# Routing-score computation moved from its own block into the first chunk of the expert MLP block

A Trainium2 kernel in raw Bass, reviewed for correctness before it was run.

## The reference

~~~python
import numpy as np
import jax
import jax.numpy as jnp
def _softmax(x, axis=-1):
    return jax.nn.softmax(x, axis=axis)
def _gelu(x):
    return jax.nn.gelu(x, approximate=True)
def _silu(x):
    return jax.nn.silu(x)
def _sigmoid(x):
    return jax.nn.sigmoid(x)
def _layernorm(x, axis=-1, eps=1e-05):
    m = jnp.mean(x, axis=axis, keepdims=True)
    v = jnp.var(x, axis=axis, keepdims=True)
    return (x - m) / jnp.sqrt(v + eps)
def _scatter_add(tgt, idx, src, axis=0):
    return tgt.at[idx].add(src)
def _segment_sum(src, seg, n):
    return jax.ops.segment_sum(src, seg, n)
kernel_name = 'mk_sandwich_d1_jaxref_r8_6ab9f4'
def setup_inputs(seed: int=0):
    np.random.seed(seed)
    _w = jnp.asarray
    def _L0_attn_setup():
        import jax, jax.numpy as jnp
        import numpy as np
        DIM = 128
        HEADS = 16
        HEAD_DIM = DIM // HEADS
        K = 13
        NS = K // 2
        SCALE = HEAD_DIM ** (-0.5)
        key = jax.random.key(seed)
        ks = jax.random.split(key, 5)
        B, L = (2, 512)
        x = jax.random.normal(ks[0], (B, L, DIM), jnp.float32)
        qkv_w = jax.random.normal(ks[1], (3 * DIM, DIM), jnp.float32) * 0.02
        qkv_b = jnp.zeros((3 * DIM,), jnp.float32)
        rpb = jax.random.normal(ks[2], (HEADS, 2 * K - 1), jnp.float32) * 0.02
        proj_w = jax.random.normal(ks[3], (DIM, DIM), jnp.float32) * 0.02
        proj_b = jnp.zeros((DIM,), jnp.float32)
        return dict(x=x, qkv_w=qkv_w, qkv_b=qkv_b, rpb=rpb, proj_w=proj_w, proj_b=proj_b)
    _L0_attn_in = _L0_attn_setup()
    def _L0_ffn_setup():
        import jax, jax.numpy as jnp
        import numpy as np
        E, D, TOP_K = (8, 128, 2)
        EPS_NORM, EPS_COS = (1e-12, 1e-08)
        def _l2norm(v, eps):
            return v / jnp.maximum(jnp.linalg.norm(v, axis=-1, keepdims=True), eps)
        def _mlp(x, gw, uw, dw):
            return jax.nn.silu(x @ gw.T) * (x @ uw.T) @ dw.T
        key = jax.random.key(seed)
        ks = jax.random.split(key, 12)
        B, S, H, F_ = (2, 256, 128, 256)
        G = E * D
        w = lambda k, shp: jax.random.normal(k, shp, dtype=jnp.float32) * 0.02
        return {'hidden_states': jax.random.normal(ks[0], (B, S, H), dtype=jnp.float32), 'gru_w_ih': w(ks[1], (3 * G, H)), 'gru_w_hh': w(ks[2], (3 * G, G)), 'expr_w': w(ks[3], (G, H)), 'ctx_w': w(ks[4], (G, H)), 'ctx_b': jnp.zeros((G,), dtype=jnp.float32), 'gate_w': w(ks[5], (E, F_, H)), 'up_w': w(ks[6], (E, F_, H)), 'down_w': w(ks[7], (E, H, F_)), 'shared_gate_w': w(ks[8], (F_, H)), 'shared_up_w': w(ks[9], (F_, H)), 'shared_down_w': w(ks[10], (H, F_))}
    _L0_ffn_in = _L0_ffn_setup()
    _d = {'L0_attn_x': _L0_attn_in['x'], 'L0_attn_qkv_w': _L0_attn_in['qkv_w'], 'L0_attn_qkv_b': _L0_attn_in['qkv_b'], 'L0_attn_rpb': _L0_attn_in['rpb'], 'L0_attn_proj_w': _L0_attn_in['proj_w'], 'L0_attn_proj_b': _L0_attn_in['proj_b'], 'L0_ffn_gru_w_ih': _L0_ffn_in['gru_w_ih'], 'L0_ffn_gru_w_hh': _L0_ffn_in['gru_w_hh'], 'L0_ffn_expr_w': _L0_ffn_in['expr_w'], 'L0_ffn_ctx_w': _L0_ffn_in['ctx_w'], 'L0_ffn_ctx_b': _L0_ffn_in['ctx_b'], 'L0_ffn_gate_w': _L0_ffn_in['gate_w'], 'L0_ffn_up_w': _L0_ffn_in['up_w'], 'L0_ffn_down_w': _L0_ffn_in['down_w'], 'L0_ffn_shared_gate_w': _L0_ffn_in['shared_gate_w'], 'L0_ffn_shared_up_w': _L0_ffn_in['shared_up_w'], 'L0_ffn_shared_down_w': _L0_ffn_in['shared_down_w']}
    _x0 = _d['L0_attn_x']
    _d['L0_attn_x'] = jax.random.normal(jax.random.fold_in(jax.random.key(seed), 1), (8, 512, 128), dtype=_x0.dtype)
    del _x0
    return _d
def reference(L0_attn_x, L0_attn_qkv_w, L0_attn_qkv_b, L0_attn_rpb, L0_attn_proj_w, L0_attn_proj_b, L0_ffn_gru_w_ih, L0_ffn_gru_w_hh, L0_ffn_expr_w, L0_ffn_ctx_w, L0_ffn_ctx_b, L0_ffn_gate_w, L0_ffn_up_w, L0_ffn_down_w, L0_ffn_shared_gate_w, L0_ffn_shared_up_w, L0_ffn_shared_down_w):
    def _L0_attn_ref(x, qkv_w, qkv_b, rpb, proj_w, proj_b):
        import jax, jax.numpy as jnp
        import numpy as np
        DIM = 128
        HEADS = 16
        HEAD_DIM = DIM // HEADS
        K = 13
        NS = K // 2
        SCALE = HEAD_DIM ** (-0.5)
        B, L, C = x.shape
        qkv = (x @ qkv_w.T + qkv_b).reshape(B, L, 3, HEADS, HEAD_DIM).transpose(2, 0, 3, 1, 4)
        q, k, v = (qkv[0] * SCALE, qkv[1], qkv[2])
        i = jnp.arange(L)
        ni = jnp.clip(i - NS, 0, L - K)
        pi = NS + jnp.where(i < NS, NS - i, 0) + jnp.where(i + NS >= L, L - i - 1 - NS, 0)
        j = jnp.arange(K)
        nbr = ni[:, None] + j[None, :]
        bidx = pi[:, None] + j[None, :]
        kg = k[:, :, nbr, :]
        vg = v[:, :, nbr, :]
        attn = jnp.einsum('bhld,bhlkd->bhlk', q, kg) + rpb[:, bidx][None]
        attn = jax.nn.softmax(attn, axis=-1)
        out = jnp.einsum('bhlk,bhlkd->bhld', attn, vg)
        out = out.transpose(0, 2, 1, 3).reshape(B, L, C)
        return out @ proj_w.T + proj_b
    def _L0_ffn_ref(hidden_states, gru_w_ih, gru_w_hh, expr_w, ctx_w, ctx_b, gate_w, up_w, down_w, shared_gate_w, shared_up_w, shared_down_w):
        import jax, jax.numpy as jnp
        import numpy as np
        E, D, TOP_K = (8, 128, 2)
        EPS_NORM, EPS_COS = (1e-12, 1e-08)
        def _l2norm(v, eps):
            return v / jnp.maximum(jnp.linalg.norm(v, axis=-1, keepdims=True), eps)
        def _mlp(x, gw, uw, dw):
            return jax.nn.silu(x @ gw.T) * (x @ uw.T) @ dw.T
        B, S, H = hidden_states.shape
        h0 = hidden_states.mean(axis=1) @ ctx_w.T + ctx_b
        xw = hidden_states @ gru_w_ih.T
        def step(h, xw_t):
            hw = h @ gru_w_hh.T
            xr, xz, xn = jnp.split(xw_t, 3, axis=-1)
            hr, hz, hnn = jnp.split(hw, 3, axis=-1)
            r = jax.nn.sigmoid(xr + hr)
            z = jax.nn.sigmoid(xz + hz)
            n = jnp.tanh(xn + r * hnn)
            h_new = (1.0 - z) * n + z * h
            return (h_new, h_new)
        _, hs = jax.lax.scan(step, h0, jnp.swapaxes(xw, 0, 1))
        routing = jnp.swapaxes(hs, 0, 1).reshape(B, S, E, D)
        routing = _l2norm(routing, EPS_NORM)
        expr = (hidden_states @ expr_w.T).reshape(B, S, E, D)
        gram = jnp.einsum('bsed,bsfd->bsef', routing, routing)
        diff = gram - jnp.eye(E, dtype=routing.dtype)
        diff_n = _l2norm(diff, EPS_NORM)
        penalty = jnp.mean(jnp.sum(diff_n ** 2, axis=(-2, -1)))
        num = jnp.sum(expr * routing, axis=-1)
        den = jnp.maximum(jnp.linalg.norm(expr, axis=-1), EPS_COS) * jnp.maximum(jnp.linalg.norm(routing, axis=-1), EPS_COS)
        cos_dist = 1.0 - num / den
        scores = (cos_dist * (1.0 + penalty)).reshape(B * S, E)
        top_v, top_i = jax.lax.top_k(scores, TOP_K)
        mult = jax.nn.softmax(top_v, axis=-1)
        onehot = jax.nn.one_hot(top_i, E, dtype=mult.dtype)
        cw = jnp.einsum('tk,tke->te', mult, onehot)
        xf = hidden_states.reshape(B * S, H)
        out = jnp.zeros_like(xf)
        for e in range(E):
            out = out + cw[:, e:e + 1] * _mlp(xf, gate_w[e], up_w[e], down_w[e])
        moe = out.reshape(B, S, H)
        shared = jax.lax.stop_gradient(_mlp(hidden_states, shared_gate_w, shared_up_w, shared_down_w))
        return moe + shared
    x = L0_attn_x
    x = x + _layernorm(_L0_attn_ref(_layernorm(x, axis=-1), L0_attn_qkv_w, L0_attn_qkv_b, L0_attn_rpb, L0_attn_proj_w, L0_attn_proj_b), axis=-1)
    x = x + _layernorm(_L0_ffn_ref(_layernorm(x, axis=-1), L0_ffn_gru_w_ih, L0_ffn_gru_w_hh, L0_ffn_expr_w, L0_ffn_ctx_w, L0_ffn_ctx_b, L0_ffn_gate_w, L0_ffn_up_w, L0_ffn_down_w, L0_ffn_shared_gate_w, L0_ffn_shared_up_w, L0_ffn_shared_down_w), axis=-1)
    return x
_drawn_inputs = setup_inputs
def setup_inputs(seed=0):
    import zlib
    import numpy as np
    out = dict(_drawn_inputs(seed))
    spreads = {'L0_attn_qkv_b': (0.0, 0.1), 'L0_attn_proj_b': (0.0, 0.1), 'L0_ffn_ctx_b': (0.0, 2.0)}
    factors = {'L0_attn_rpb': 6.176, 'L0_ffn_ctx_w': 13.885}
    for name, (base, spread) in spreads.items():
        noise = np.random.default_rng([zlib.crc32(name.encode()), seed]).standard_normal(out[name].shape)
        drawn = base * np.exp(spread * noise) if base else spread * noise
        out[name] = jnp.asarray(drawn.astype(out[name].dtype))
    for name, factor in factors.items():
        out[name] = (out[name] * factor).astype(out[name].dtype)
    return out
~~~

## The kernel before

This version passed the check below.

Parts that the change does not touch are left out, as marked.

~~~python
from contextlib import ExitStack
import concourse.bass as bass
from concourse import mybir
F32 = mybir.dt.float32
F16 = mybir.dt.float16
U32 = mybir.dt.uint32
ALU = mybir.AluOpType
ACT = mybir.ActivationFunctionType
AX_X = mybir.AxisListType.X
RMAX = bass.bass_isa.ReduceOp.max
RADD = bass.bass_isa.ReduceOp.add
P = 128
BANK = 512
def sandwich(nc, x, qkv_w, qkv_b, rpb, proj_w, proj_b, w_ih, w_hh, expr_w, ctx_w, ctx_b,
             gate_w, up_w, down_w, sgate_w, sup_w, sdown_w, out):
    B, L, C = x.shape
    HEADS = rpb.shape[0]
    K = (rpb.shape[1] + 1) // 2
    NS = K // 2
    HD = C // HEADS
    QSCALE = float(HD) ** -0.5
    TOK = B * L
    TPS = L // P
    G = w_hh.shape[1]
    GM = G // P
    CH = GM
    NEXP = gate_w.shape[0]
    FF = gate_w.shape[1]
    FC = FF // P
    NE = NEXP + 1
    SP_T = P // B
    NT = TOK // P
    HALF = CH // 2
    WIN = K * HEADS
    EPS = 1e-5
    assert C == P and B * 4 == 32 and G == NEXP * P and GM == 8
    x2_dram = nc.dram_tensor("x2_scratch", (B, L, C), F32, kind="Internal").ap()
    hs_dram = nc.dram_tensor("hs_scratch", (L, P, CH * B), F32, kind="Internal").ap()
    ctx = ExitStack()
    with ctx:
        def sb(name, shape, dt=F32):
            return ctx.enter_context(nc.sbuf_tensor(name, shape, dt))
        def sem(name):
            return ctx.enter_context(nc.semaphore(name))
        psum = ctx.enter_context(nc.psum_tensor("psum", [P, 8, BANK], F32))
# ... lines 46 to 97 left out
        with nc.Block() as block:
            @block.sync
            def _(sp):
# ... lines 101 to 112 left out
                sp.dma_start(qkv_bias[:, :], qkv_b.rearrange("(n p) -> p n", p=P),
                             allow_slow_non_contiguous=True).then_inc(in_ready, 16)
                sp.dma_start(ctx_bias[:, :], ctx_b.rearrange("(c p) -> p c", p=P),
                             allow_slow_non_contiguous=True).then_inc(in_ready, 16)
                for t in range(TPS):
                    lo, hi = (NS if t == 0 else 0), (P - NS if t == TPS - 1 else P)
# ... lines 119 to 121 left out
                for n in range(NS):
                    for row, t, col in ((n, 0, 2 * NS - n), (P - NS + n, TPS - 1, NS - 1 - n)):
                        sp.dma_start(bias_win[row:row + 1, t, :, :], rpb[:, col:col + K].unsqueeze(0)).then_inc(bias_in, 16)
                sp.wait_ge(in_ready, 16 * (3 + B))
            @block.gpsimd
            def _(pool):
                nc.gpsimd.memset(ident[:, :], 0.0).then_inc(zeroed, 1)
                nc.gpsimd.memset(spread[:, :, :], 0.0).then_inc(zeroed, 1)
                nc.gpsimd.memset(head_of[:, :], 1.0).then_inc(zeroed, 1)
                nc.gpsimd.memset(eps[:, :], EPS)
                pool.wait_ge(zeroed, 3)
                nc.gpsimd.affine_select(out=ident[:, :], in_=ident[:, :], compare_op=ALU.not_equal, fill=1.0,
                                        base=0, pattern=[[-1, P]], channel_multiplier=1).then_inc(consts, 1)
                sv = spread[:, :, :].rearrange("p j (h d) -> p j h d", h=HEADS)
                nc.gpsimd.affine_select(out=sv, in_=sv, compare_op=ALU.not_equal, fill=1.0, base=0,
                                        pattern=[[-HEADS, P // HEADS], [-1, HEADS], [0, HD]],
                                        channel_multiplier=1).then_inc(consts, 1)
                nc.gpsimd.affine_select(out=head_of[:, :], in_=head_of[:, :], compare_op=ALU.is_ge, fill=0.0,
                                        base=0, pattern=[[-HD, HEADS]], channel_multiplier=1).then_inc(consts, 1)
                pool.wait_ge(consts, 3)
                nc.gpsimd.affine_select(out=head_of[:, :], in_=head_of[:, :], compare_op=ALU.is_ge, fill=0.0,
                                        base=HD - 1, pattern=[[HD, HEADS]], channel_multiplier=-1).then_inc(consts, 1)
            @block.tensor
            def _(pe):
# ... lines 146 to 225 left out
        T_BANK, PROJ_BANK, PT_BANK = 3, 6, 7
# ... lines 227 to 251 left out
        with nc.Block() as block:
# ... lines 253 to 269 left out
            def _(dve):
                def step(c):
# ... lines 272 to 284 left out
                    if has_c:
                        dve.wait_ge(proj_ps, c + 1)
                        nc.vector.tensor_tensor(att, psum[:, PROJ_BANK, :].rearrange("p (t c) -> p t c", t=TPS),
                                                proj_bias[:, :].unsqueeze(1).to_broadcast([P, TPS, C]),
                                                ALU.add).then_inc(proj_read, 1)
                    if has_v:
                        dve.wait_ge(qkv_done, 3 * v + 3)
# ... lines 292 to 306 left out
                    if has_c:
                        dve.drain()
                        nc.vector.tensor_tensor(x2, att, x_all[:, bass.ds(c * TPS, TPS), :], ALU.add).then_inc(x2_done, 1)
                    value_product(8)
                    if has_c:
# ... lines 312 to 315 left out
                    if has_s:
# ... lines 317 to 324 left out
                        nc.vector.tensor_tensor(scores, scores, top[:, :, :].unsqueeze(2).to_broadcast([P, TPS, K, HEADS]),
                                                ALU.subtract).then_inc(shifted, 1)
                    value_product(9)
                    if has_c:
# ... lines 329 to 358 left out
                dve.drain()
                nc.vector.tensor_reduce(w_top[:, :], w_max[:, :], axis=AX_X, op=ALU.max).then_inc(top_row, 1)
                dve.wait_ge(top_all, 1)
                nc.vector.tensor_scalar(w_all[:, :], w_all[:, :], 2.0 ** -100, None, ALU.max)
# ... lines 363 to 367 left out
            @block.gpsimd
            def _(pool):
                with pool.Fori(0, B) as b:
                    pool.wait_ge(qkv_done, 3 * b + 2)
                    for j in pooled:
                        for q_of, k_of in window_ops(j):
                            last = nc.gpsimd.tensor_tensor(q_of(att_prod[:, j, :]), q_of(qT), k_of(kT), ALU.mult)
                        last.then_inc(qk_pool, 1)
                pool.wait_ge(top_row, 1)
                nc.gpsimd.partition_all_reduce(w_all[:, :], w_top[:, :], P, RMAX).then_inc(top_all, 1)
            @block.scalar
            def _(act):
                def roots(k, n):
                    act.wait_ge(norm_var[k], n)
                    nc.scalar.activation(std[:, k, :], mv[:, k, :, 1], ACT.Sqrt, bias=eps[:, 0:1]).then_inc(norm_std[k], 1)
                def step(c):
                    s = c + 2
# ... lines 385 to 398 left out
                    if present(s):
                        act.wait_ge(shifted, s + 1)
                        nc.scalar.activation(probs, scores, ACT.Exp).then_inc(exps, 1)
                    if present(c):
                        act.wait_ge(xn2T_ps, c + 1)
                        dst = xn2T[:, :].rearrange("p (t b) -> p t b", b=B)[:, :, bass.ds(c, 1)]
                        nc.scalar.copy(dst, psum[:, T_BANK, :].unsqueeze(2)).then_inc(xn2T_done, 1)
                    if present(s):
                        act.wait_ge(pT_ps, s + 1)
# ... lines 408 to 412 left out
            def _(pe):
                def step(c):
                    s, v = c + 2, c + 1
                    has_s, has_v = present(s), present(v)
                    def project_in(n):
                        if has_s:
                            nc.tensor.matmul(psum[:, T_BANK, :], wqp[:, n * P:(n + 1) * P], xnT,
                                             start=True, stop=True).then_inc(qkv_ps, 1)
                    def score(j):
                        if j in pooled:
                            pe.wait_ge(qk_pool, len(pooled) * s + pooled.index(j) + 1)
# ... lines 424 to 431 left out
                    def spread_key(j):
                        if has_v:
                            half, rows = (0, P) if j < P // HEADS else (1, WIN - P)
                            nc.tensor.matmul(psum[:, j % 3, :], spread[0:rows, j % (P // HEADS), :], pT[half][0:rows, :],
                                             start=True, stop=True).then_inc(spread_ps, 1)
                    def project(j):
                        if has_v:
# ... lines 439 to 504 left out
        with nc.Block() as block:
# ... lines 506 to 550 left out
            def _(dve):
# ... lines 552 to 557 left out
                with dve.Fori(0, GM // 2) as i:
                    for q in range(2):
                        for g in range(3):
                            dve.wait_ge(rec_hi, 6 * i + 3 * q + g + 4)
                            hi, lo = (w_hh_s[:, s, q, :, g, bass.ds(i * 32, 32)] for s in range(2))
                            nc.vector.scalar_tensor_tensor(lo, in_groups(g), scale_f[:, 0:1], hi,
                                                           ALU.mult, ALU.subtract).then_inc(rec_lo, 1)
        HB = HALF * B
        NSHIFT = NEXP // 2 + 1
        WRAP = NEXP + NSHIFT - 1
# ... lines 568 to 646 left out
        with nc.Block() as block:
            @block.gpsimd
            def _(pool):
                nc.gpsimd.memset(h_parts[:, :, :, :], 0.0).then_inc(cleared, 1)
                nc.gpsimd.memset(x_parts[:, L + 1, :], 0.0)
                nc.gpsimd.memset(x_parts[:, L, :], 0.0)
                nc.gpsimd.memset(history[:, :, :, :, :], 0.0)
                nc.gpsimd.memset(x_tile[:, :], 0.0)
                nc.gpsimd.tensor_copy(ident_16[:, :], ident[:, :])
                pool.wait_ge(h0_top, 1)
                nc.gpsimd.partition_all_reduce(h_all[:, :], w_top[:, :], P, RMAX).then_inc(h0_all, 1)
            @block.scalar
            def _(act):
# ... lines 660 to 663 left out
            def _(dve):
                nc.vector.tensor_reduce(x_mean[:, :], xn2T[:, :].rearrange("p (t b) -> p b t", b=B), axis=AX_X, op=ALU.add)
                dve.drain()
                nc.vector.tensor_scalar(x_mean[:, :], x_mean[:, :], 1.0 / L, None, ALU.mult).then_inc(mean_done, 1)
                dve.wait_ge(h0_ps, 1)
                dve.wait_ge(cleared, 1)
# ... lines 670 to 673 left out
                nc.vector.tensor_reduce(w_top[:, :], h_full[:, 0, :], axis=AX_X, op=ALU.max,
                                        apply_absolute_value=True).then_inc(h0_top, 1)
                dve.wait_ge(h0_all, 1)
                nc.vector.tensor_scalar(h_all[:, :], h_all[:, :], 1.0, None, ALU.max)
# ... lines 678 to 708 left out
        with nc.Block() as block:
            PAIRS = SP_T // 2
            XN_BANK = 2
            EARLY = 2
# ... lines 713 to 717 left out
            @block.gpsimd
            def _(pool):
                nc.gpsimd.tensor_copy(x_now[:, :], x_parts[:, 0:2, :].rearrange("p t k -> p (t k)")).then_inc(x_staged, 1)
                def pair(n, i, first):
                    t0 = n * SP_T + 2 * i
                    pool.wait_ge(x_used, n * PAIRS + i + 1)
                    nc.gpsimd.tensor_copy(x_now[:, :].rearrange("p (t k) -> p t k", t=2), x_parts[:, bass.ds(t0 + 2, 2), :]).then_inc(x_staged, 1)
                    for q in range(2):
                        for half in range(2):
                            pool.wait_ge(rz_done[half], t0 + q + 1)
                            nc.gpsimd.tensor_tensor(keep[:, half, :], rz[:, half, 1, :], h_full[:, q, half * HB:(half + 1) * HB], ALU.mult)
                            nc.gpsimd.tensor_scalar(not_z[:, half, :], rz[:, half, 1, :], neg_h_scale[:, 0:1], h_scale_f[:, 0:1], ALU.mult, ALU.add).then_inc(keep_done[half], 1)
                    if first:
                        nc.gpsimd.tensor_copy(x_tile[:, :], xn2T[:, bass.ds(n * P, P)]).then_inc(tile_staged, 1)
                over_steps(pool, pair)
            @block.tensor
            def _(pe):
# ... lines 735 to 754 left out
                token_n()
                def pair(n, i, first):
                    t0 = n * SP_T + 2 * i
                    for q in range(2):
                        t1 = t0 + q + 1
                        if q == 0:
                            pe.wait_ge(bank_free[0], t1)
                            token_share(0)
                        else:
                            pe.wait_ge(x_staged, n * PAIRS + i + 2)
                            pe.wait_ge(xn_read, n * PAIRS + i + 1)
# ... lines 766 to 774 left out
                        state_share(q, 1, range(EARLY, CH)).then_inc(gates_ps[1], 1)
                        if first and q == 0:
                            pe.wait_ge(kept, n * SP_T + 2)
                            pe.wait_ge(tile_staged, n + 1)
                            pe.wait_ge(tile_read, n + 1)
                            tile_products(pe).then_inc(tile_ps, 1)
                over_steps(pe, pair)
            @block.vector
            def _(dve):
                def summed(q, half, g, n):
                    by_part = turned[:, half, g:g + n, :].rearrange("p g (k s b) -> p (g k) s b", s=4, b=B)
                    return nc.vector.tensor_tensor(by_chunk(gates[:, half, g:g + n, :].rearrange("p g k -> p (g k)")),
                                                   by_part[:, :, 2 * q, :], by_part[:, :, 2 * q + 1, :], ALU.add)
                def turn_xn(pairs):
                    dve.wait_ge(xn_ps, pairs)
# ... lines 790 to 792 left out
                    nc.vector.tensor_tensor(xn_pair[:, :, :, :], by_part[:, :, :, 0, :], by_part[:, :, :, 1, :],
                                            ALU.add).then_inc(xn_ready, 1)
                def turn(t1, q, half):
                    bank = psum[:, half, 0:3 * P].rearrange("p (g r) -> p g r", g=3)
# ... lines 797 to 801 left out
                def before_tanh(t1, q, half):
# ... lines 803 to 810 left out
                    nc.vector.tensor_tensor(by_chunk(pre_n[:, half, 1, :]), by_chunk(pre_n[:, half, 0, :]),
                                            xn_pair[:, half * HALF:(half + 1) * HALF, q, :], ALU.add).then_inc(pre_done[half], 1)
                def after_tanh(t1, q, half):
                    dve.wait_ge(n_done[half], t1)
# ... lines 815 to 818 left out
                    dve.wait_ge(fresh_done[half], t1)
                    nc.vector.tensor_tensor(part(parts, 2 * (1 - q)), by_chunk(fresh[:, half, :]), by_chunk(keep[:, half, :]), ALU.add)
                    nc.vector.tensor_tensor(full, fresh[:, half, :], keep[:, half, :], ALU.add).then_inc(first_part[half], 1)
                    dve.wait_ge(first_part[half], t1)
                    nc.vector.tensor_tensor(part(parts, 2 * (1 - q) + 1), by_chunk(full), part(parts, 2 * (1 - q)), ALU.subtract).then_inc(h_ready[half], 1)
                def pair(n, i, first):
                    t0 = n * SP_T + 2 * i
                    for q in range(2):
# ... lines 827 to 833 left out
                        if q == 0:
                            dve.wait_ge(tile_read, n + 2)
                            state_dots(i).then_inc(multiplied, 1)
                            dve.wait_ge(multiplied, t0 + 1)
                            sum_dots(n, i, 0, NSHIFT).then_inc(dots_half, 1)
                        else:
                            turn_xn(n * PAIRS + i + 2)
                            dve.wait_ge(dots_half, n * PAIRS + i + 1)
                            expr_dots(i).then_inc(multiplied, 1)
                            dve.wait_ge(xn_ready, n * PAIRS + i + 2)
                            dve.wait_ge(multiplied, t0 + 2)
                            sum_dots(n, i, NSHIFT, 2).then_inc(dots_done, 1)
                turn_xn(1)
                dve.wait_ge(xn_ready, 1)
                over_steps(dve, pair)
            @block.scalar
            def _(act):
                def pair(n, i, first):
                    t0 = n * SP_T + 2 * i
                    for q in range(2):
# ... lines 854 to 863 left out
                        nc.scalar.copy(history[:, :, :, bass.ds(2 * i + q, 1), :].rearrange("p c s t b -> p c s (t b)"),
                                       h_parts[:, 1 - q, :, 2 * (1 - q) * B:2 * (2 - q) * B].rearrange("p c (s b) -> p c s b", b=B)
                                       ).then_inc(kept, 1)
                        if first and q == 0:
                            act.wait_ge(dots_done, n * PAIRS + 1)
                            tile_copies(act).then_inc(tile_read, 1)
                over_steps(act, pair)
        taken[0] = 0
        expT = carve(NE, 6, P)
        mix = carve(NT, NEXP)
        ew_in = [sem("ew_in0"), sem("ew_in1")]
        ew_tr = sem("ew_tr")
# ... lines 876 to 879 left out
        for kind, (w, sw) in enumerate(((gate_w, sgate_w), (up_w, sup_w), (down_w, sdown_w))):
            for lo in range(0, NEXP, 4):
                loads.append((kind, lo, 4, w[lo:lo + 4]))
            loads.append((kind, NEXP, 1, sw.unsqueeze(0)))
        with nc.Block() as block:
            @block.sync
            def _(sp):
                for n, (kind, lo, ne, w) in enumerate(loads):
                    if n >= 2:
                        sp.wait_ge(ew_tr, n - 1)
                    if kind < 2:
                        sp.dma_start(raw[n % 2][:, 0:2 * ne * P].rearrange("p (e k) -> p e k", k=P), w.rearrange("e (f p) k -> p (e f) k", p=P)).then_inc(ew_in[n % 2], 16)
                    else:
                        sp.dma_start(raw[n % 2][:, 0:2 * ne * P].rearrange("p (e k) -> p e k", k=FF), w.rearrange("e p k -> p e k")).then_inc(ew_in[n % 2], 16)
            @block.tensor
# ... lines 895 to 905 left out
            def _(act):
                act.wait_ge(last_ps, 1)
                tile_copies(act).then_inc(last_read, 1)
                for n, (kind, lo, ne, w) in enumerate(loads):
                    act.wait_ge(ew_tr, n + 1)
                    for h in range((ne + 1) // 2):
                        k = min(2, ne - 2 * h)
                        last = nc.scalar.copy(expT[:, lo + 2 * h:lo + 2 * h + k, 2 * kind:2 * kind + 2, :],
                                              psum[:, 2 * (n % 2) + h, 0:2 * k * P].rearrange("p (e f r) -> p e f r", e=k, f=2))
                    last.then_inc(ew_out, 1)
            @block.vector
            def _(dve):
                dve.wait_ge(last_read, 1)
                for e in range(NEXP):
                    expr_dots(e)
                    dve.drain()
                    sum_dots(NT, e, NSHIFT, 2)
                    dve.drain()
                    state_dots(e)
                    dve.drain()
                    sum_dots(NT, e, 0, NSHIFT)
                    dve.drain()
        dots = gram[:, 1:NT + 1, :, :]
        wrap = NEXP // 2
        def wide(name, n=NEXP):
            return carve(NT, n)
        length = wide("length")
        inv12 = wide("inv12", NEXP + wrap)
        e_len = wide("e_len")
        gsq = carve(NT, NEXP + wrap)
        row_sq = wide("row_sq")
        tmp = wide("tmp")
        tmp2 = wide("tmp2")
        score = wide("score")
        best = wide("best")
        best_at = carve(NT, NEXP).bitcast(U32)
        best_f = wide("best_f")
        places = carve(NEXP)
        pen = carve(4)
        pair = carve(NT, 4)
        roots_done = sem("roots_done")
        row_summed = sem("row_summed")
        row_root = sem("row_root")
        penalty_part = sem("penalty_part")
        penalty_sum = sem("penalty_sum")
        places_set = sem("places_set")
        gap_done = sem("gap_done")
        gap_exp = sem("gap_exp")
        with nc.Block() as block:
            @block.scalar
            def _(act):
                nc.scalar.activation(length, dots[:, :, :, 0], ACT.Sqrt)
                nc.scalar.activation(e_len, dots[:, :, :, NSHIFT + 1], ACT.Sqrt).then_inc(roots_done, 1)
                act.wait_ge(row_summed, 1)
                nc.scalar.activation(tmp, row_sq, ACT.Sqrt).then_inc(row_root, 1)
                act.wait_ge(gap_done, 1)
                nc.scalar.activation(pair[:, :, 1:2], pair[:, :, 0:1], ACT.Exp).then_inc(gap_exp, 1)
            @block.gpsimd
            def _(pool):
                nc.gpsimd.iota(places, pattern=[[1, NEXP]], base=0, channel_multiplier=0, allow_small_or_imprecise_dtypes=True).then_inc(places_set, 1)
                pool.wait_ge(penalty_part, 1)
                nc.gpsimd.partition_all_reduce(pen[:, 1:2], pen[:, 0:1], P, RADD).then_inc(penalty_sum, 1)
            @block.vector
            def _(dve):
                v = nc.vector
                def tt(o, a, b_, op):
                    r = v.tensor_tensor(o, a, b_, op)
                    dve.drain()
                    return r
                def ts(o, a, s1, s2, op0, op1=None):
                    r = v.tensor_scalar(o, a, s1, s2, op0, op1) if op1 is not None else v.tensor_scalar(o, a, s1, s2, op0)
                    dve.drain()
                    return r
                dve.wait_ge(roots_done, 1)
                inv = inv12[:, :, 0:NEXP]
                ts(inv, length, 1e-12, None, ALU.max)
                v.reciprocal(inv, inv)
                dve.drain()
                v.tensor_copy(inv12[:, :, NEXP:], inv12[:, :, 0:wrap])
                dve.drain()
                tt(tmp, dots[:, :, :, 0], inv, ALU.mult)
                tt(tmp, tmp, inv, ALU.mult)
                ts(tmp, tmp, 1.0, None, ALU.subtract)
                tt(row_sq, tmp, tmp, ALU.mult)
                for s in range(1, wrap + 1):
                    n = NEXP if s < wrap else wrap
                    g = gsq[:, :, wrap:wrap + n]
                    tt(g, dots[:, :, 0:n, s], inv12[:, :, 0:n], ALU.mult)
                    tt(g, g, inv12[:, :, s:s + n], ALU.mult)
                    tt(g, g, g, ALU.mult)
                    tt(row_sq[:, :, 0:n], row_sq[:, :, 0:n], g, ALU.add)
                    first = min(n, NEXP - s)
                    tt(row_sq[:, :, s:s + first], row_sq[:, :, s:s + first], g[:, :, 0:first], ALU.add)
                    if first < n:
                        tt(row_sq[:, :, 0:n - first], row_sq[:, :, 0:n - first], g[:, :, first:n], ALU.add)
                dve.drain().then_inc(row_summed, 1)
                dve.wait_ge(row_root, 1)
                ts(tmp, tmp, 1e-12, None, ALU.max)
                v.reciprocal(tmp, tmp)
                dve.drain()
                tt(tmp2, row_sq, tmp, ALU.mult)
                tt(tmp2, tmp2, tmp, ALU.mult)
                v.tensor_reduce(pen[:, 0:1], tmp2.rearrange("p t e -> p (t e)"), axis=AX_X, op=ALU.add).then_inc(penalty_part, 1)
                dve.drain()
                tt(tmp2, length, inv, ALU.mult)
                ts(tmp2, tmp2, 1e-8, None, ALU.max)
                ts(tmp, e_len, 1e-8, None, ALU.max)
                tt(tmp, tmp, tmp2, ALU.mult)
                v.reciprocal(tmp, tmp)
                dve.drain()
                tt(score, dots[:, :, :, NSHIFT], inv, ALU.mult)
                tt(score, score, tmp, ALU.mult)
                ts(score, score, -1.0, 1.0, ALU.mult, ALU.add)
                dve.wait_ge(penalty_sum, 1)
                ts(pen[:, 2:3], pen[:, 1:2], 1.0 / TOK, 1.0, ALU.mult, ALU.add)
                ts(score, score, pen[:, 2:3], None, ALU.mult)
                for n in range(NT):
                    v.max(best[:, n, :], score[:, n, :])
                dve.drain()
                for n in range(NT):
                    v.max_index(best_at[:, n, :], best[:, n, :], score[:, n, :])
                dve.drain()
                v.tensor_copy(best_f, best_at)
                tt(pair[:, :, 0:1], best[:, :, 1:2], best[:, :, 0:1], ALU.subtract)
                dve.drain().then_inc(gap_done, 1)
                dve.wait_ge(gap_exp, 1)
                dve.wait_ge(places_set, 1)
                ts(pair[:, :, 2:3], pair[:, :, 1:2], 1.0, None, ALU.add)
                v.reciprocal(pair[:, :, 2:3], pair[:, :, 2:3])
                dve.drain()
                tt(pair[:, :, 3:4], pair[:, :, 1:2], pair[:, :, 2:3], ALU.mult)
                every = places.unsqueeze(1).to_broadcast([P, NT, NEXP])
                tt(tmp, every, best_f[:, :, 0:1].to_broadcast([P, NT, NEXP]), ALU.is_equal)
                tt(mix, tmp, pair[:, :, 2:3].to_broadcast([P, NT, NEXP]), ALU.mult)
                tt(tmp, every, best_f[:, :, 1:2].to_broadcast([P, NT, NEXP]), ALU.is_equal)
                tt(tmp, tmp, pair[:, :, 3:4].to_broadcast([P, NT, NEXP]), ALU.mult)
                tt(mix, mix, tmp, ALU.add)
        QT = BANK // P
        RING = 3
        UNITS = NE * FC
        hid_a = [carve(BANK) for _ in range(RING)]
        hid = [carve(BANK) for _ in range(2 * FC)]
        acc = carve(QT, C)
        x2_in = carve(QT, C)
        y_out = carve(QT, C)
        x2t_in = sem("x2t_in")
        gate_ps = sem("gate_ps")
        silu_done = sem("silu_done")
        hid_done = sem("hid_done")
        down_ps = sem("down_ps")
        down_read = sem("down_read")
        f_var = sem("f_var")
        f_std = sem("f_std")
        y_done = sem("y_done")
        y_stored = sem("y_stored")
        def token_rows(dram, tile):
            return dram.rearrange("b t c -> t b c")[bass.ds(tile * SP_T, SP_T)]
        def over_chunks(eng, body):
            body(0, False)
            with eng.Fori(0, NT // QT - 1) as i:
                body(i + 1, True)
        with nc.Block() as block:
            @block.sync
            def _(sp):
                sp.sem_inc(y_done, 1)
                sp.sem_inc(y_stored, 16 * QT)
                with sp.Fori(0, NT // QT) as i:
                    sp.wait_ge(y_done, i + 1)
                    for t in range(QT):
                        sp.dma_start(x2_in[:, t, :], token_rows(x2_dram, i * QT + t)).then_inc(x2t_in, 16)
                    sp.wait_ge(y_done, i + 2)
                    for t in range(QT):
                        sp.dma_start(token_rows(out, i * QT + t), y_out[:, t, :]).then_inc(y_stored, 16)
                sp.wait_ge(y_stored, 16 * NT + 16 * QT)
            @block.tensor
            def _(pe):
                pe.sem_inc(hid_done, RING)
                pe.sem_inc(down_read, 2)
                with pe.Fori(0, NT // QT) as i:
                    toks = xn2T[:, bass.ds(i * BANK, BANK)]
                    def down(e):
                        pe.wait_ge(hid_done, UNITS * i + FC * (e + 1) + RING)
                        pe.wait_ge(down_read, NE * i + e + (2 if e == 0 else 1))
                        for t in range(QT):
                            for f in range(FC):
                                last = nc.tensor.matmul(psum[:, 6 + e % 2, t * P:(t + 1) * P],
                                                        hid[(FC * e + f) % (2 * FC)][:, t * P:(t + 1) * P],
                                                        expT[:, e, 4 + f, :], start=(f == 0), stop=(f == FC - 1))
                        last.then_inc(down_ps, 1)
                    for e in range(NE):
                        for f in range(FC):
                            u = FC * e + f
                            pe.wait_ge(hid_done, UNITS * i + u + 1)
                            for k in range(2):
                                last = nc.tensor.matmul(psum[:, 2 * (u % RING) + k, :], expT[:, e, FC * k + f, :], toks,
                                                        start=True, stop=True)
                            last.then_inc(gate_ps, 1)
                        if e >= 1:
                            down(e - 1)
                    down(NE - 1)
            @block.scalar
            def _(act):
                def roots(n):
                    act.wait_ge(f_var, n)
                    nc.scalar.activation(std[:, 0, :], mv[:, 0, :, 1], ACT.Sqrt, bias=eps[:, 0:1]).then_inc(f_std, 1)
                def chunk(i, follows):
                    for u in range(UNITS):
                        act.wait_ge(gate_ps, UNITS * i + u + 1)
                        act.wait_ge(hid_done, UNITS * i + u + 1)
                        nc.scalar.activation(hid_a[u % RING], psum[:, 2 * (u % RING), :], ACT.Silu).then_inc(silu_done, 1)
                        if follows and u == FC:
                            roots(i)
                over_chunks(act, chunk)
                roots(NT // QT)
            @block.vector
            def _(dve):
                def tail_stats():
                    for t in range(QT):
                        nc.vector.bn_stats(stats[:, 0, t, :], acc[:, t, :])
                    dve.drain()
                    for t in range(QT):
                        last = nc.vector.bn_aggr(mv[:, 0, t, :], stats[:, 0, t, :])
                    last.then_inc(f_var, 1)
                def tail_apply(n):
                    dve.wait_ge(f_std, n)
                    nc.vector.reciprocal(rstd[:, 0, :], std[:, 0, :])
                    dve.drain()
                    for t in range(QT):
                        nc.vector.tensor_scalar(acc[:, t, :], acc[:, t, :], mv[:, 0, t, 0:1], rstd[:, 0, t:t + 1], ALU.subtract, ALU.mult)
                    dve.drain()
                    dve.wait_ge(x2t_in, 16 * QT * n)
                    dve.wait_ge(y_stored, 16 * QT * n)
                    nc.vector.tensor_tensor(y_out, acc, x2_in, ALU.add).then_inc(y_done, 1)
                def chunk(i, follows):
                    def collect(e):
                        dve.wait_ge(down_ps, NE * i + e + 1)
                        for t in range(QT):
                            y = psum[:, 6 + e % 2, t * P:(t + 1) * P]
                            if e == 0:
                                w = mix[:, bass.ds(i * QT + t, 1), e:e + 1].rearrange("p a b -> p (a b)")
                                last = nc.vector.tensor_scalar(acc[:, t, :], y, w, None, ALU.mult)
                            elif e < NEXP:
                                w = mix[:, bass.ds(i * QT + t, 1), e:e + 1].rearrange("p a b -> p (a b)")
                                last = nc.vector.scalar_tensor_tensor(acc[:, t, :], y, w, acc[:, t, :], ALU.mult, ALU.add)
                            else:
                                last = nc.vector.tensor_tensor(acc[:, t, :], y, acc[:, t, :], ALU.add)
                        last.then_inc(down_read, 1)
                        dve.drain()
                    for e in range(NE):
                        for f in range(FC):
                            u = FC * e + f
                            dve.wait_ge(silu_done, UNITS * i + u + 1)
                            if e >= 2:
                                dve.wait_ge(down_ps, NE * i + e - 1)
                            nc.vector.tensor_tensor(hid[u % (2 * FC)], hid_a[u % RING], psum[:, 2 * (u % RING) + 1, :], ALU.mult).then_inc(hid_done, 1)
                        if follows and e == 0:
                            tail_stats()
                        if follows and e == 1:
                            tail_apply(i)
                            dve.drain()
                        if e >= 1:
                            collect(e - 1)
                    collect(NE - 1)
                over_chunks(dve, chunk)
                tail_stats()
                tail_apply(NT // QT)
_INS = ['L0_attn_x', 'L0_attn_qkv_w', 'L0_attn_qkv_b', 'L0_attn_rpb', 'L0_attn_proj_w', 'L0_attn_proj_b',
        'L0_ffn_gru_w_ih', 'L0_ffn_gru_w_hh', 'L0_ffn_expr_w', 'L0_ffn_ctx_w', 'L0_ffn_ctx_b', 'L0_ffn_gate_w',
        'L0_ffn_up_w', 'L0_ffn_down_w', 'L0_ffn_shared_gate_w', 'L0_ffn_shared_up_w', 'L0_ffn_shared_down_w']
_OUTS = [((8, 512, 128), 'float32')]
def kernel(**inputs):
    import numpy as _np
    import concourse.bacc as _bacc
    from concourse import mybir as _mybir
    from concourse.bass_utils import run_bass_kernel_spmd as _run
    nc = _bacc.Bacc("TRN2", target_bir_lowering=False, num_devices=1)
    arrays, args = {}, []
    for name in _INS:
        a = _np.ascontiguousarray(inputs[name])
        arrays[f"in_{name}_dram"] = a
        args.append(nc.dram_tensor(f"in_{name}_dram", a.shape, _mybir.dt.from_np(a.dtype), kind="ExternalInput").ap())
    for i, (shape, dtype) in enumerate(_OUTS):
        dt = _mybir.dt.from_np(_np.dtype(dtype))
        args.append(nc.dram_tensor(f"out_{i}_dram", shape, dt, kind="ExternalOutput").ap())
    sandwich(nc, *args)
    r = _run(nc, [arrays], core_ids=[0])
    got = tuple(r.results[0][f"out_{i}_dram"] for i in range(len(_OUTS)))
    return got[0]
~~~

## The change

The separate block that turns the stored dot products into expert weights `mix` is dissolved. Its ScalarE, GpSimd and VectorE parts become helper functions called inside the expert block. The gate, up and first down matmuls can then run while VectorE scores the tokens, because only `collect` needs `mix`. The arithmetic and the semaphores of the scoring stay as they were.

~~~diff
--- before.py
+++ after.py
@@ -950,97 +950,94 @@
         penalty_sum = sem("penalty_sum")
         places_set = sem("places_set")
         gap_done = sem("gap_done")
         gap_exp = sem("gap_exp")
-        with nc.Block() as block:
-            @block.scalar
-            def _(act):
-                nc.scalar.activation(length, dots[:, :, :, 0], ACT.Sqrt)
-                nc.scalar.activation(e_len, dots[:, :, :, NSHIFT + 1], ACT.Sqrt).then_inc(roots_done, 1)
-                act.wait_ge(row_summed, 1)
-                nc.scalar.activation(tmp, row_sq, ACT.Sqrt).then_inc(row_root, 1)
-                act.wait_ge(gap_done, 1)
-                nc.scalar.activation(pair[:, :, 1:2], pair[:, :, 0:1], ACT.Exp).then_inc(gap_exp, 1)
-            @block.gpsimd
-            def _(pool):
-                nc.gpsimd.iota(places, pattern=[[1, NEXP]], base=0, channel_multiplier=0, allow_small_or_imprecise_dtypes=True).then_inc(places_set, 1)
-                pool.wait_ge(penalty_part, 1)
-                nc.gpsimd.partition_all_reduce(pen[:, 1:2], pen[:, 0:1], P, RADD).then_inc(penalty_sum, 1)
-            @block.vector
-            def _(dve):
-                v = nc.vector
-                def tt(o, a, b_, op):
-                    r = v.tensor_tensor(o, a, b_, op)
-                    dve.drain()
-                    return r
-                def ts(o, a, s1, s2, op0, op1=None):
-                    r = v.tensor_scalar(o, a, s1, s2, op0, op1) if op1 is not None else v.tensor_scalar(o, a, s1, s2, op0)
-                    dve.drain()
-                    return r
-                dve.wait_ge(roots_done, 1)
-                inv = inv12[:, :, 0:NEXP]
-                ts(inv, length, 1e-12, None, ALU.max)
-                v.reciprocal(inv, inv)
+        def length_roots():
+            nc.scalar.activation(length, dots[:, :, :, 0], ACT.Sqrt)
+            nc.scalar.activation(e_len, dots[:, :, :, NSHIFT + 1], ACT.Sqrt).then_inc(roots_done, 1)
+        def score_roots(act):
+            act.wait_ge(row_summed, 1)
+            nc.scalar.activation(tmp, row_sq, ACT.Sqrt).then_inc(row_root, 1)
+            act.wait_ge(gap_done, 1)
+            nc.scalar.activation(pair[:, :, 1:2], pair[:, :, 0:1], ACT.Exp).then_inc(gap_exp, 1)
+        def score_sums(pool):
+            nc.gpsimd.iota(places, pattern=[[1, NEXP]], base=0, channel_multiplier=0, allow_small_or_imprecise_dtypes=True).then_inc(places_set, 1)
+            pool.wait_ge(penalty_part, 1)
+            nc.gpsimd.partition_all_reduce(pen[:, 1:2], pen[:, 0:1], P, RADD).then_inc(penalty_sum, 1)
+        def scoring(dve):
+            v = nc.vector
+            def tt(o, a, b_, op):
+                r = v.tensor_tensor(o, a, b_, op)
                 dve.drain()
-                v.tensor_copy(inv12[:, :, NEXP:], inv12[:, :, 0:wrap])
+                return r
+            def ts(o, a, s1, s2, op0, op1=None):
+                r = v.tensor_scalar(o, a, s1, s2, op0, op1) if op1 is not None else v.tensor_scalar(o, a, s1, s2, op0)
                 dve.drain()
-                tt(tmp, dots[:, :, :, 0], inv, ALU.mult)
-                tt(tmp, tmp, inv, ALU.mult)
-                ts(tmp, tmp, 1.0, None, ALU.subtract)
-                tt(row_sq, tmp, tmp, ALU.mult)
-                for s in range(1, wrap + 1):
-                    n = NEXP if s < wrap else wrap
-                    g = gsq[:, :, wrap:wrap + n]
-                    tt(g, dots[:, :, 0:n, s], inv12[:, :, 0:n], ALU.mult)
-                    tt(g, g, inv12[:, :, s:s + n], ALU.mult)
-                    tt(g, g, g, ALU.mult)
-                    tt(row_sq[:, :, 0:n], row_sq[:, :, 0:n], g, ALU.add)
-                    first = min(n, NEXP - s)
-                    tt(row_sq[:, :, s:s + first], row_sq[:, :, s:s + first], g[:, :, 0:first], ALU.add)
-                    if first < n:
-                        tt(row_sq[:, :, 0:n - first], row_sq[:, :, 0:n - first], g[:, :, first:n], ALU.add)
-                dve.drain().then_inc(row_summed, 1)
-                dve.wait_ge(row_root, 1)
-                ts(tmp, tmp, 1e-12, None, ALU.max)
-                v.reciprocal(tmp, tmp)
-                dve.drain()
-                tt(tmp2, row_sq, tmp, ALU.mult)
-                tt(tmp2, tmp2, tmp, ALU.mult)
-                v.tensor_reduce(pen[:, 0:1], tmp2.rearrange("p t e -> p (t e)"), axis=AX_X, op=ALU.add).then_inc(penalty_part, 1)
-                dve.drain()
-                tt(tmp2, length, inv, ALU.mult)
-                ts(tmp2, tmp2, 1e-8, None, ALU.max)
-                ts(tmp, e_len, 1e-8, None, ALU.max)
-                tt(tmp, tmp, tmp2, ALU.mult)
-                v.reciprocal(tmp, tmp)
-                dve.drain()
-                tt(score, dots[:, :, :, NSHIFT], inv, ALU.mult)
-                tt(score, score, tmp, ALU.mult)
-                ts(score, score, -1.0, 1.0, ALU.mult, ALU.add)
-                dve.wait_ge(penalty_sum, 1)
-                ts(pen[:, 2:3], pen[:, 1:2], 1.0 / TOK, 1.0, ALU.mult, ALU.add)
-                ts(score, score, pen[:, 2:3], None, ALU.mult)
-                for n in range(NT):
-                    v.max(best[:, n, :], score[:, n, :])
-                dve.drain()
-                for n in range(NT):
-                    v.max_index(best_at[:, n, :], best[:, n, :], score[:, n, :])
-                dve.drain()
-                v.tensor_copy(best_f, best_at)
-                tt(pair[:, :, 0:1], best[:, :, 1:2], best[:, :, 0:1], ALU.subtract)
-                dve.drain().then_inc(gap_done, 1)
-                dve.wait_ge(gap_exp, 1)
-                dve.wait_ge(places_set, 1)
-                ts(pair[:, :, 2:3], pair[:, :, 1:2], 1.0, None, ALU.add)
-                v.reciprocal(pair[:, :, 2:3], pair[:, :, 2:3])
-                dve.drain()
-                tt(pair[:, :, 3:4], pair[:, :, 1:2], pair[:, :, 2:3], ALU.mult)
-                every = places.unsqueeze(1).to_broadcast([P, NT, NEXP])
-                tt(tmp, every, best_f[:, :, 0:1].to_broadcast([P, NT, NEXP]), ALU.is_equal)
-                tt(mix, tmp, pair[:, :, 2:3].to_broadcast([P, NT, NEXP]), ALU.mult)
-                tt(tmp, every, best_f[:, :, 1:2].to_broadcast([P, NT, NEXP]), ALU.is_equal)
-                tt(tmp, tmp, pair[:, :, 3:4].to_broadcast([P, NT, NEXP]), ALU.mult)
-                tt(mix, mix, tmp, ALU.add)
+                return r
+            dve.wait_ge(roots_done, 1)
+            inv = inv12[:, :, 0:NEXP]
+            ts(inv, length, 1e-12, None, ALU.max)
+            v.reciprocal(inv, inv)
+            dve.drain()
+            v.tensor_copy(inv12[:, :, NEXP:], inv12[:, :, 0:wrap])
+            dve.drain()
+            tt(tmp, dots[:, :, :, 0], inv, ALU.mult)
+            tt(tmp, tmp, inv, ALU.mult)
+            ts(tmp, tmp, 1.0, None, ALU.subtract)
+            tt(row_sq, tmp, tmp, ALU.mult)
+            for s in range(1, wrap + 1):
+                n = NEXP if s < wrap else wrap
+                g = gsq[:, :, wrap:wrap + n]
+                tt(g, dots[:, :, 0:n, s], inv12[:, :, 0:n], ALU.mult)
+                tt(g, g, inv12[:, :, s:s + n], ALU.mult)
+                tt(g, g, g, ALU.mult)
+                tt(row_sq[:, :, 0:n], row_sq[:, :, 0:n], g, ALU.add)
+                first = min(n, NEXP - s)
+                tt(row_sq[:, :, s:s + first], row_sq[:, :, s:s + first], g[:, :, 0:first], ALU.add)
+                if first < n:
+                    tt(row_sq[:, :, 0:n - first], row_sq[:, :, 0:n - first], g[:, :, first:n], ALU.add)
+            dve.drain().then_inc(row_summed, 1)
+            dve.wait_ge(row_root, 1)
+            ts(tmp, tmp, 1e-12, None, ALU.max)
+            v.reciprocal(tmp, tmp)
+            dve.drain()
+            tt(tmp2, row_sq, tmp, ALU.mult)
+            tt(tmp2, tmp2, tmp, ALU.mult)
+            v.tensor_reduce(pen[:, 0:1], tmp2.rearrange("p t e -> p (t e)"), axis=AX_X, op=ALU.add).then_inc(penalty_part, 1)
+            dve.drain()
+            tt(tmp2, length, inv, ALU.mult)
+            ts(tmp2, tmp2, 1e-8, None, ALU.max)
+            ts(tmp, e_len, 1e-8, None, ALU.max)
+            tt(tmp, tmp, tmp2, ALU.mult)
+            v.reciprocal(tmp, tmp)
+            dve.drain()
+            tt(score, dots[:, :, :, NSHIFT], inv, ALU.mult)
+            tt(score, score, tmp, ALU.mult)
+            ts(score, score, -1.0, 1.0, ALU.mult, ALU.add)
+            dve.wait_ge(penalty_sum, 1)
+            ts(pen[:, 2:3], pen[:, 1:2], 1.0 / TOK, 1.0, ALU.mult, ALU.add)
+            ts(score, score, pen[:, 2:3], None, ALU.mult)
+            for n in range(NT):
+                v.max(best[:, n, :], score[:, n, :])
+            dve.drain()
+            for n in range(NT):
+                v.max_index(best_at[:, n, :], best[:, n, :], score[:, n, :])
+            dve.drain()
+            v.tensor_copy(best_f, best_at)
+            tt(pair[:, :, 0:1], best[:, :, 1:2], best[:, :, 0:1], ALU.subtract)
+            dve.drain().then_inc(gap_done, 1)
+            dve.wait_ge(gap_exp, 1)
+            dve.wait_ge(places_set, 1)
+            ts(pair[:, :, 2:3], pair[:, :, 1:2], 1.0, None, ALU.add)
+            v.reciprocal(pair[:, :, 2:3], pair[:, :, 2:3])
+            dve.drain()
+            tt(pair[:, :, 3:4], pair[:, :, 1:2], pair[:, :, 2:3], ALU.mult)
+            every = places.unsqueeze(1).to_broadcast([P, NT, NEXP])
+            tt(tmp, every, best_f[:, :, 0:1].to_broadcast([P, NT, NEXP]), ALU.is_equal)
+            tt(mix, tmp, pair[:, :, 2:3].to_broadcast([P, NT, NEXP]), ALU.mult)
+            tt(tmp, every, best_f[:, :, 1:2].to_broadcast([P, NT, NEXP]), ALU.is_equal)
+            tt(tmp, tmp, pair[:, :, 3:4].to_broadcast([P, NT, NEXP]), ALU.mult)
+            tt(mix, mix, tmp, ALU.add)
         QT = BANK // P
         RING = 3
         UNITS = NE * FC
         hid_a = [carve(BANK) for _ in range(RING)]
@@ -1114,10 +1111,16 @@
                         act.wait_ge(hid_done, UNITS * i + u + 1)
                         nc.scalar.activation(hid_a[u % RING], psum[:, 2 * (u % RING), :], ACT.Silu).then_inc(silu_done, 1)
                         if follows and u == FC:
                             roots(i)
+                        if not follows and u == 2 * FC - 1:
+                            score_roots(act)
+                length_roots()
                 over_chunks(act, chunk)
                 roots(NT // QT)
+            @block.gpsimd
+            def _(pool):
+                score_sums(pool)
             @block.vector
             def _(dve):
                 def tail_stats():
                     for t in range(QT):
@@ -1162,8 +1165,10 @@
                             tail_stats()
                         if follows and e == 1:
                             tail_apply(i)
                             dve.drain()
+                        if not follows and e == 1:
+                            scoring(dve)
                         if e >= 1:
                             collect(e - 1)
                     collect(NE - 1)
                 over_chunks(dve, chunk)
~~~

## The check

The check is the build for the chip, then a run in the instruction-level simulator with its race detector on. The run must end, and the outputs must be finite and agree with the reference within bounds. The ways it can end:

A. it passes
B. a data race: two accesses to the same memory (SBUF, PSUM or DRAM) that nothing orders, a PSUM bank conflict among them
C. a semaphore race: a wait that different increments can meet, or an increment or clear that is not ordered with a wait and can change what the wait sees
D. deadlock or hang: instructions wait on each other for ever, whether the build finds the cycle, the simulator stops, or the run times out
E. NaN or inf turns up in an output or on the way
F. wrong values: finite, but they differ from the reference by more than the check allows
G. a read of memory that was never written or still holds another tile's data, or an access out of bounds
H. the build refuses the kernel: no space, an operand or instruction that the hardware rules do not allow, or a check of the builder such as low-precision accumulation
I. the chip stops the program with an error

## The review, before the run

The arithmetic and operands of the scoring are unchanged. What can break is ordering: a block barrier is gone, and two in-order queues now carry two jobs each. With FC = 2, NE = 9, RING = 3 and NT/QT = 8, the first chunk can be followed by hand.

**Circular waits.**
- ScalarE runs `length_roots()`, then Silu for u = 0..3, then `score_roots(act)` at `u == 2 * FC - 1`, which is u = 3.
- VectorE multiplies u = 0..3, then calls `scoring(dve)` at e = 1, before `collect(0)`.
- Silu 3 needs `hid_done` >= 4. TensorE seeds 3 and the product for u = 0 makes 4, so it does not depend on scoring.
- VectorE's u = 3 product needs `silu_done` >= 4, which ScalarE has posted before it blocks on `row_summed`.
- The handshakes `row_summed`/`row_root` and `gap_done`/`gap_exp` then occur in the same order on both queues.
- GpSimd waits only on `penalty_part`, which VectorE posts before it waits on `penalty_sum`.

**TensorE meanwhile.**
- After four products `hid_done` is 7.
- `down(0)` needs 5 and `down(1)` needs 7. Their `down_read` waits, 2 and 2, are met by the seed of 2.
- Unit 6 needs 7 and may start. Unit 7 needs 8 and waits until scoring ends.
- VectorE's `collect(0)` needs `down_ps` >= 1, which `down(0)` posts without `mix`. No cycle is found.

**Trip counts.** `over_chunks` calls `body(0, False)` once outside the loop, and every `Fori` trip has `follows` True. Each scoring semaphore is therefore incremented once and waited at 1. `length_roots()` and `score_sums(pool)` also run once.

**`mix`.** The last scoring operation is `tt(mix, mix, tmp, ALU.add)`, and `tt` ends in `dve.drain()`. The only readers are the `collect` calls on the same engine, the first of them after scoring. The drain replaces the removed barrier, as it already does for `acc` and `rstd`.

**Cross-engine temporaries.**
- `length` and `e_len` are ordered by `roots_done`.
- `row_sq` and `tmp` are ordered by the drain that posts `row_summed`, then by `row_root`.
- `pair` column 1 is ordered by `gap_done` and `gap_exp`.
- `pen` is ordered by `penalty_part` and `penalty_sum`.
- `places` is ordered by `places_set`.

**Buffers newly live together.** `hid_a`, `hid` and `x2_in` are now written while `dots`, `inv12`, `gsq` and the other score tiles are live. All the carved ones come after the same `taken[0] = 0`, with no later reset before `acc`, so `carve` gives them separate ranges.

`gram`, which backs `dots`, is allocated in lines left out. It was filled during the recurrence and again while `expT` was being written, so it must lie apart from that low part of the carved area. An overlap with the later `hid` range would have been harmless before and would matter now. Nothing shown suggests one, but this is the place that deserves the least trust.

**Shared small tiles.** In the expert block `std`, `mv`, `stats` and `rstd` belong to the tail statistics only. Scoring touches none of them, and the first tail runs in chunk 1.

**PSUM.** Scoring uses none. ScalarE still reads the even bank of a ring pair and VectorE the odd one, and the `hid_done` and `down_read` guards are unchanged. GpSimd touches SBUF only.

**Semaphore races.** `hid_done` keeps two incrementers, but VectorE's first product depends through `silu_done` and `gate_ps` on matmuls issued after TensorE's seed. The new waits each have one producer.

**Names and build.** The helpers close over `tmp`, `pair`, `dots`, `wrap`, `score` and `mix`, none of which is rebound at that scope before the calls. `n`, `g`, `first` and `v` are local to `scoring`. The instructions and shapes were all built before. Sqrt, Exp and Silu now alternate in one stream. The Trainium skill's page "ScalarE: Activation LUTs" says the back end puts a table load before an activation that needs one, so this costs time and not correctness.

**Numerics.** The operations and their order are the same, so the guarded reciprocals behave as before.

Chances: A 92%, B 3%, C 1%, D 1%, E 0.5%, F 1%, G 0.5%, H 0.7%, I 0.3%.

Forecast: A

## The result

The version passed the check.

## Which parts matter

Each of these was run through the same check:

- the change without its part at lines 1118 to 1120 (from `over_chunks(act, chunk)`) of the kernel before: deadlocked ("DeadlockException: Deadlock detected! / simulate(): machine quiescent with 14 timeline(s) still parked — deadlock: /   core 0 I-3607: parked on SemWait { wait: SyncWait { sync_type: semaphore, id: 213, ant_name: Some("y_done"), wait_mode: sem_ge_reg, wait_value: None, wait_reg: Some("SP_tmp_3604") }, receive_overhead_ns: 0 }")
- the change without its part at lines 1166 to 1166 (from `if e >= 1:`) of the kernel before: deadlocked ("DeadlockException: Deadlock detected! / simulate(): machine quiescent with 17 timeline(s) still parked — deadlock: /   core 0 I-3607: parked on SemWait { wait: SyncWait { sync_type: semaphore, id: 213, ant_name: Some("y_done"), wait_mode: sem_ge_reg, wait_value: None, wait_reg: Some("SP_tmp_3604") }, receive_overhead_ns: 0 }")

## Why

The change removes the barrier between the scoring and the expert block. From then on the order inside each engine's queue, plus the semaphores, must do its work. The full version passed the check with the race detector on. Two runs with a part left out show that the calls on the different engines depend on one another.

**Where ScalarE may block.** `score_roots(act)` begins with `act.wait_ge(row_summed, 1)` and is called at `u == 2 * FC - 1`, which is u = 3.
- VectorE calls `scoring(dve)` in its e = 1 step, after the products for u = 0..3. The last of these waits for `silu_done` >= 4.
- ScalarE has issued Silu 3 by then, so VectorE can reach `row_summed`.
- Called after Silu 1 instead, `score_roots` would leave `silu_done` at 2 while VectorE waits for 3, and neither would move (not run).
- Too late also fails. Before scoring `hid_done` stands at 3 + 4 = 7, and TensorE's unit 7 needs 8. So `gate_ps` stops at 7, and Silu 7 would wait on a product that comes after scoring (not run).
- By this count a call after u = 3 to 6 meets neither cycle (u = 3 is the one that was run).

**TensorE during scoring.** `down(0)` and `down(1)` need `hid_done` 5 and 7, and `down_read` 2 and 2. The seed of 2 meets both `down_read` waits. `down(0)` therefore posts `down_ps`, and `collect(0)` can proceed once `mix` exists.

**`mix`.** `scoring(dve)` stands before `collect(e - 1)` in the same step, and its last operation goes through `tt`, which ends in `dve.drain()`. With the two calls swapped, `collect(0)` would read `mix` before it is computed (not run).

**Without the part at lines 1118 to 1120.** By the line numbers this part is the insertions before `over_chunks(act, chunk)` and before `@block.vector`: the ScalarE calls and the GpSimd block.
- On VectorE, `dve.wait_ge(roots_done, 1)` stands in `scoring`, in the first chunk, ahead of `collect(0)` and of every `tail_apply`.
- Its only increment is in `length_roots`, which no longer runs, so VectorE stops there.
- On SP, `y_done` is seeded with 1, so the first trip's `sp.wait_ge(y_done, i + 1)` passes and `sp.wait_ge(y_done, i + 2)` needs 2.
- The next increment is at the end of `tail_apply`, first reached in the second chunk. SP's wait, the one printed, is thus a consequence of VectorE's.

**Without the part at line 1166.** This is the call of `scoring(dve)`.
- ScalarE stops at `act.wait_ge(row_summed, 1)` after Silu 3, because the only increment of `row_summed` is in `scoring`.
- VectorE goes on to u = 4, whose product waits for `silu_done` >= 5. ScalarE would post that only after its own wait.
- SP again waits on `y_done`, whose next increment is behind VectorE.

**Trip counts.** `over_chunks` calls `body(0, False)` once, and the loop passes `True`. The scoring runs once, which matches waits for 1.

**Not settled.** The messages print only the wait on `y_done`; the upstream waits are read from the code. Why 14 timelines are parked in one run and 17 in the other is not shown. The storage behind `dots` is set in lines left out, so only the passing run speaks for its being apart from the `hid` buffers. No run shows how much time the overlap saves.

## On a chip

The expert block, which already mixed Sqrt and Silu on ScalarE, now also runs Exp there. The Trainium skill's "ScalarE: Activation LUTs" says that a function missing from the active table set gives a wrong result without a fault, that the compiler back end normally prevents this, and that sqrt has a loose error budget, so table placement and near-tied expert scores remain to be compared on a chip. Nothing shown says how closely the simulator follows those tables.

## The review in hindsight

The forecast was right. The deciding step was the trace across the two queues: "VectorE's u = 3 product needs `silu_done` >= 4, which ScalarE has posted before it blocks on `row_summed`." It was joined to the count that TensorE can post `down_ps` for `down(0)` with `hid_done` at 7 and `down_read` at its seed. Together they rule out, for the first chunk, a circular wait between engines that now carry two jobs each.

The two runs with a part left out agree with that reading. Each removes one side of the scoring handshakes, and each ends in a deadlock.

The review also closed another risk by code: the drain inside `tt`, and the call of `scoring(dve)` before `collect(e - 1)`, order `mix` on one engine. Its least trusted place, a possible overlap of `gram` with the later `hid` range, could not be decided from the lines shown. The passing run gives no sign of it. No real flaw in the reasoning stands out.

## What to carry to other kernels

When work from a separate block is folded into a pipelined block, count how far every engine can run before the first new wait, using the seeded semaphore values. Find both the earliest and the latest place where the new wait can stand without holding back something its own producer needs. Check each wait's value against how often the part with its increment runs: for a wait at 1 that is met once, as in the scoring here, once is enough. When a deadlock message names only one waiter, follow the increments it needs back to the engine that stopped first.
